# A change to a kernel

A Trainium2 kernel in raw Bass. Each change is traced through the code before it is run; then its result is given, and at the end why.

## The inputs

The reference program's inputs, by name, type and shape:

~~~text
x: float32 [4, 512, 256]
cond_1024: float32 [4, 256]
L0_cond_W_z: float32 [256, 256]
L0_cond_U_z: float32 [256, 256]
L0_cond_C_z: float32 [256, 256]
L0_cond_b_z: float32 [256]
L0_cond_W_r: float32 [256, 256]
L0_cond_U_r: float32 [256, 256]
L0_cond_C_r: float32 [256, 256]
L0_cond_b_r: float32 [256]
L0_cond_W: float32 [256, 256]
L0_cond_U: float32 [256, 256]
L0_cond_C: float32 [256, 256]
L0_cond_b: float32 [256]
L0_ffn_w_r: float32 [256, 1]
L0_ffn_b_r: float32 [1]
L0_ffn_W1: float32 [256, 1024]
L0_ffn_b1: float32 [1024]
L0_ffn_W2: float32 [1024, 256]
L0_ffn_b2: float32 [256]
L1_cond_gate_w: float32 [768, 4]
L1_cond_gate_b: float32 [4]
L1_cond_time_w: float32 [256, 8]
L1_cond_time_b: float32 [8]
L1_cond_ew1: float32 [4, 256, 1024]
L1_cond_eb1: float32 [4, 1024]
L1_cond_ew2: float32 [4, 1024, 256]
L1_cond_eb2: float32 [4, 256]
L1_cond_sw1: float32 [256, 1024]
L1_cond_sb1: float32 [1024]
L1_cond_sw2: float32 [1024, 256]
L1_cond_sb2: float32 [256]
L1_ffn_wg: float32 [64, 256]
L1_ffn_shared_w1: float32 [1536, 256]
L1_ffn_shared_w2: float32 [256, 768]
L1_ffn_expert_w1: float32 [64, 1536, 256]
L1_ffn_expert_w2: float32 [64, 256, 768]
~~~

## The kernel

This version passes the check below. Parts that the changes do not touch are left out, as marked.

~~~python
from contextlib import ExitStack
import numpy as np
import concourse.bass as bass
from concourse import mybir
F32 = mybir.dt.float32
BF16 = mybir.dt.bfloat16
F16 = mybir.dt.float16
F32R = mybir.dt.float32r
U32 = mybir.dt.uint32
ALU = mybir.AluOpType
ACT = mybir.ActivationFunctionType
AX = mybir.AxisListType
P = 128
B, S, D = 4, 512, 256
# ... lines 15 to 17 left out
KH = HID // P
# ... lines 19 to 21 left out
SPAN = 40
LAST = S // SPAN * SPAN
# ... lines 24 to 44 left out
def up_columns(bank, f, n):
    at = (1 + f % 2) * B * SPAN
    return bank[6 + f // 2 % 2][:, at:at + n]
def block_columns(bank, span, d, n):
    q = (span + 1) % 2 if span + 1 < S // SPAN else span % 2
    return bank[2 * d + q][:, SPAN * KD * B:SPAN * KD * B + n]
def program(nc, A, out):
    with ExitStack() as ctx:
        def sb(name, shape, dt=F32):
            return ctx.enter_context(nc.sbuf_tensor(name, shape, dt))
        def sem(name):
            return ctx.enter_context(nc.semaphore(name))
        bank = [ctx.enter_context(nc.psum_tensor(f"bank{i}", [P, 512], F32)) for i in range(8)]
# ... lines 58 to 60 left out
        ident = sb("ident", [P, P])
        ones = sb("ones", [P, P])
# ... lines 63 to 65 left out
        FF = KD * HID + KH * D
# ... lines 67 to 71 left out
        b1, b2 = sb("b1", [P, KH]), sb("b2", [P, KD])
        W1, W2 = cut(0, KD, HID), cut(KD * HID, KH, D)
        s_up, s_down = sem("ffn_up_loaded"), sem("ffn_down_loaded")
        def load_ffn_up(eng):
            eng.dma_start(b1[:], A["L0_ffn_b1"]).then_inc(s_up, 16)
# ... lines 77 to 88 left out
        def load_gate(eng, raw):
# ... lines 90 to 93 left out
            eng.dma_start(raw[:, 0:KD * HID].rearrange("p (k f) -> p k f", k=KD),
                          A["L1_cond_sw1"].rearrange("(k p) f -> p k f", p=P)).then_inc(s_shared, 16)
            eng.dma_start(raw[:, KD * HID:FF].rearrange("p (f d) -> p f d", f=KH),
# ... lines 97 to 108 left out
        with ExitStack() as weights:
            raw = weights.enter_context(nc.sbuf_tensor("raw", [P, FF], F32))
# ... lines 111 to 113 left out
            blk = early.enter_context(nc.sbuf_tensor("ffn_out", [P, KD, B, S], F32))
            w16_1 = [halves[:, q, 0:KD * HID].rearrange("p (k f) -> p k f", k=KD) for q in range(2)]
            w16_2 = [halves[:, q, KD * HID:FF].rearrange("p (f d) -> p f d", f=KH) for q in range(2)]
            WIDE = B * SPAN
            steps_at, hid16_at = KD * WIDE, 3 * KD * WIDE
            full_at, scale_at = hid16_at + KH * WIDE, hid16_at + (KH + FULLS) * WIDE
            h_steps = raw[:, steps_at:hid16_at].bitcast(F16).rearrange("p (x q t c) -> p x q t c", x=2, q=2, t=SPAN)
            hid16 = raw[:, hid16_at:full_at].bitcast(F16).rearrange("p (x u c) -> p x u c", x=2, u=KH)
            full16 = raw[:, full_at:scale_at].rearrange("p (u c) -> p u c", u=FULLS)
            fsc, silu_c = raw[:, scale_at:scale_at + 18], raw[:, scale_at + 18:scale_at + 18 + KD * B].rearrange("p (k b) -> p k b", k=KD)
            tail = S - LAST
            x_last = raw[:, scale_at + 32:scale_at + 32 + KD * B * tail].rearrange("p (k b t) -> p k b t", k=KD, b=B)
            ffn_sems = [sem(name) for name in ("ffn_hidden_pre", "ffn_hidden_done", "ffn_hidden_high", "ffn_hidden_low", "ffn_block_pre", "ffn_block_done")]
            under = (w16_1, w16_2, h_steps, hid16, full16, blk, x_last, fsc, silu_c, b1, b2)
            gru(nc, sem, A, bank, xT, hist, ident, ones, ones_bf, condT, slot_row, s_x, s_const,
# ... lines 129 to 133 left out
            last_under = (w16_1, w16_2, lambda x, k: h_steps[:, x, LAST // SPAN % 2, 0:tail, k * B:(k + 1) * B],
                          [[hid16[:, x, u, 0:n_last] for u in range(KH)] for x in range(2)],
                          [full16[:, u, 0:n_last] for u in range(FULLS)], blk, x_last, fsc, silu_c, b1, b2)
            dense(nc, sem, A, bank, xT, hist, ident, ones, ones_bf, wr_rep, br,
                  (gw, gb, tw, tb, eb1, eb2), raw, dense_w, parts, last_under, ffn_sems,
# ... lines 139 to 152 left out
                eng.dma_start(ring[u][:], A["ew"][u]).then_inc(s_ew[u], 16)
        def name_rows(pool, to, e, s):
            for c in range(2):
                nc.gpsimd.tensor_copy(to[c][:], tok[c][:, e:e + 1]).then_inc(s, 1)
            pool.wait_ge(s, e * 2 + 2)
        def gather(pool, e):
            u = e % GOT
            name_rows(pool, idx[u], e, s_idx)
            for c in range(2):
                nc.gpsimd.indirect_dma_start(
                    out=got[u][c][:], out_offset=None, in_=ctx_rows[:, :],
                    in_offset=bass.IndirectOffsetOnAxis(ap=idx[u][c][:, 0:1], axis=0)).then_inc(s_got[u], 16)
        base_sems = routing(nc, sem, A, bank, xT, hist, ident, ones, ones_bf, idle_rows, slot_row, (turn, sw1, sw2), s_wg, s_sw, load_experts, gather,
                tok, ctx_rows, out, s_base)
        ring += [sb(f"ring{u}", [P, WROW]) for u in range(AHEAD, RING)]
        experts(nc, sem, A, bank, ident, ring, s_ew, got, last_rows, s_got, gather, name_rows, out, s_base, xT, hist, base_sems)
def gru(nc, sem, A, bank, xT, hist, ident, ones, ones_bf, condT, slot_row, s_x, s_const, load_ffn_up, load_ffn_down, load_next,
        up_loaded, down_loaded, shared_loaded, raw, shared_parts, under, ffn_sems, wr, wr_rep, idle_rows):
    with ExitStack() as own:
        def t(name, shape, dt=F32):
            return own.enter_context(nc.sbuf_tensor(name, shape, dt))
        w16_1, w16_2, h_steps, hid16, full16, blk, x_last, fsc, silu_c, b1, b2 = under
        STARTS = tuple(range(0, S, SPAN))
        LENGTHS = tuple(min(SPAN, S - at) for at in STARTS)
        SPANS = len(STARTS)
        FINAL = SPANS - 1
        EARLY = 2 * SPAN
        C2 = KD * B
        TOP_EXP = STATE_EXP = 14
        EXP_BITS, BIAS, MANTISSA = 0x7f800000, 127, 23
        U = t("U", [P, GATES, KD, D])
        W = t("W", [P, GATES, KD, D])
        Us = t("Us", [P, GATES, 2, KD, D], F16)
        W_part = [t(f"W_part{p}", [P, GATES, KD, D], F32R) for p in range(2)]
        x_part = [t(f"in_part{p}", [P, KD, B, S], F32R) for p in range(2)]
        C = t("C", [P, GATES, KD, D])
        bias_rows = t("bias_rows", [GATES * KD, P])
        bias = t("bias", [P, GATES * KD])
        cond_bias = t("cond_bias", [P, GATES * KD, B])
        vb = t("vb", [P, GATES, KD, B])
        zeros = t("zeros", [P, 512], BF16)
        peak = t("peak", [P, GATES])
        peaks = t("peaks", [GATES, 5])
        scales = t("scales", [GATES, 3 * GATES])
        scale = t("scale", [P, 3 * GATES + 1])
        ring = t("ring", [P, 2 * SEG, C2])
        nz, keep, step_in = t("nz", [P, C2]), t("keep", [P, C2]), t("step_in", [P, C2])
# ... lines 200 to 206 stand in the diff
        rh_low, step_low = t("rh_low", [P, C2, 3], F16), t("step_low", [P, C2, 3], F16)
        r, nz_one = r_h[:, :, 1], nz[:]
        z, cand = z_cand[:, :, 1], z_cand[:, :, 2]
        s_w = [sem(f"input_weights_loaded{g}") for g in range(GATES)]
        s_cw = [sem(f"cond_weights_loaded{g}") for g in range(GATES)]
        s_ct, s_uw = sem("cond_loaded"), sem("recurrent_loaded")
        s_whi, s_wlo = sem("input_weights_high"), sem("input_weights_low")
        s_xhi, s_xlo = sem("inputs_high"), sem("inputs_low")
        s_uhi, s_ulo = sem("recurrent_high"), sem("recurrent_low")
        s_xe, s_id, s_cb = sem("early_inputs_loaded"), sem("identity_loaded"), sem("biases_loaded")
        s_v, s_vb = sem("cond_term_and_biases_turned"), sem("cond_term_scaled")
        s_bias = sem("biases_copied_and_added")
        s_set = sem("constants_set")
        s_peak, s_pt, s_sc = sem("peaks_found"), sem("scale_products"), sem("scale_chain")
        s_scale = sem("scale_spread")
        s_xw, s_first, s_seed = sem("input_product"), sem("first_span_seeded"), sem("span_seeded")
        s_hhi, s_hlo, s_h, s_hr = sem("h_hi"), sem("h_lo"), sem("h_full"), sem("h_beside_r")
        s_rp, s_zp, s_cp = sem("r_pre"), sem("z_pre"), sem("cand_pre")
        s_r, s_z, s_nz, s_c = sem("r_done"), sem("z_done"), sem("one_less_z_done"), sem("cand_done")
        s_rhhi, s_rhlo = sem("rh_hi"), sem("rh_lo")
        s_khi, s_klo, s_k = sem("keep_hi"), sem("keep_lo"), sem("keep_full")
        s_shi, s_slo, s_s = sem("step_hi"), sem("step_lo"), sem("step_full")
        s_zero = sem("factors_set")
        s_hist = sem("hist_copied")
        s_nhi, s_nlo = sem("shared_weights_high"), sem("shared_weights_low")
        s_tz = sem("z_turned")
        s_f1, s_f2, s_f3 = sem("ffn_peaks_found"), sem("ffn_peaks_moved"), sem("ffn_scale_chain")
        s_w16hi, s_w16lo = sem("ffn_weights_high"), sem("ffn_weights_low")
        s_fup, s_gelu, s_fhi, s_flo, s_fdn, s_blk = ffn_sems
        s_silu = sem("cond_silu")
        s_bx = sem("inputs_added_to_block")
        names = (("W_r", "U_r", "C_r", "b_r"), ("W_z", "U_z", "C_z", "b_z"), ("W", "U", "C", "b"))
        PART_OF = ((0, 1), (0,))
        GROUPS = GATES * KD
        TERMS = KD * len(MEET)
        FIRST_HIGH_AT, FIRST_LOW_AT = TERMS + B, (13, 17)
        HIGH_AT, LOW_AT = 4, (7, 8)
        WIDE = B * SPAN
        pre = [[bank[2 * g + q][:, 0:SPAN * C2].rearrange("p (t m b) -> p t m b", t=SPAN, m=KD) for q in range(2)] for g in range(GATES)]
        def product(span, n):
            v = bank[6 + n // GATES][:, n % GATES * WIDE:] if span == 0 else bank[6 + n % 2]
            return v[:, 0:B * LENGTHS[span]].rearrange("p (b t) -> p b t", b=B)
        def pre_of(g, q, jj):
            return pre[g][q][:, jj].rearrange("p m b -> p (m b)")
        def steps_of(v, span):
            return v[:, :, :, STARTS[span]:STARTS[span] + LENGTHS[span]]
        def place(j):
            return j // SPAN, j % SPAN
        def part_of(p, j):
            if j < 0:
                return h_steps[:, p, 1, SPAN - 1]
            return h_steps[:, p, j // SPAN % 2, j % SPAN]
        def columns(span):
# ... lines 260 to 265 stand in the diff
        def ffn_piece(i, n=None):
            c = i % PAIRS
            if i < PAIRS:
                a, z = (c * 2 * P, (c + 1) * 2 * P) if n is None else (c * 2 * P + n * 64, c * 2 * P + (n + 1) * 64)
                return W1_raw[:, :, a:z], w16_1[0][:, :, a:z], w16_1[1][:, :, a:z]
            if n is None:
                return [v[:, 2 * c:2 * c + 2] for v in (W2_raw, w16_2[0], w16_2[1])]
            return [v[:, 2 * c + n // 2, n % 2 * P:(n % 2 + 1) * P] for v in (W2_raw, w16_2[0], w16_2[1])]
        def shared_piece(i, a=0, z=CHUNK):
            return [v[:, i * CHUNK + a:i * CHUNK + z] for v in (raw, shared_parts[0], shared_parts[1])]
        FFN_HIGH_AT = ((0, 28), (0, 29), (0, 34), (0, 35), (0, 39), (1, 2), (1, 3), (1, 5))
        FFN_LOW_AT = [(0, at) for at in range(29, 40)] + [(1, at) for at in (0, 1, 2, 3, 4, 5, 6, 9, 10, 15, 16, 21, 22, 27, 27, 28, 28, 33, 33, 34, 35)]
        BUSY = (2, 3, 4, 5, 10, 11, 16, 17, 22, 23, 28, 29, 34, 35, 38, 39)
        BUSY_FINAL = (1, 2, 3, 4, 5, 6, 7, 8, 9, 10, 12, 13, 20, 25, 26)
        SHARED_HIGH_AT = [(span, SPAN - 1) for span in range(3, 11)]
        SHARED_LOW_AT = [(span, at) for span in range(4, 12) for at in range(LOWS)]
        GELU_AT = (10, 11, 16, 17, 22, 23, 28, 29)
        SPLIT_AT = ((11, 12), (13, 14), (17, 18), (19, 20), (23, 24), (25, 26), (29, 30), (31, 32))
        BLOCK_AT, CLEAR_AT = (2, 3), (34, 35)
        GELU_FINAL_AT = (3, 4, 6, 7, 9, 10, 12, 13)
        SPLIT_FINAL_AT = ((4, 5), (6, 7), (8, 9), (10, 11), (12, 13), (14, 15), (16, 17), (18, 19))
        BLOCK_FINAL_AT, CLEAR_FINAL_AT, BLOCK_LAST_AT = (1, 2), (5, 8), (25, 26)
        ADD_BLOCK_AT, ADD_STATE_AT = (36, 37), (38, 39)
        ADD_BLOCK_FINAL_AT, ADD_STATE_FINAL_AT = (20, 21), (22, 23)
        ADD_BLOCK_LAST_AT, ADD_STATE_LAST_AT, KEEP_LAST_AT = (27, 28), (29, 30), 20
        UP_TERMS = [(k, w, 0) for k in range(KD) for w in range(2)] + [(k, 0, 1) for k in range(KD)]
        DOWN_TERMS = [(f, d, i) for f in range(KH) for d in range(KD) for i in range(len(MEET))]
        BEHIND_R = {36: [(5, 0, 0), (5, 0, 1)], 37: [(5, 0, 2), (6, 0, 0)], 38: [(6, 0, 1), (6, 0, 2)], 39: [(7, 0, 0), (7, 0, 1)]}
        AT_END = [(5, 1, 2), (6, 1, 0), (6, 1, 1), (6, 1, 2), (7, 1, 0), (7, 1, 1), (7, 1, 2), (7, 0, 2)]
        LAST_OF = {5: (5, 0, 2), 6: (6, 0, 2), 7: (7, 0, 2)}
        IN_ORDER = DOWN_TERMS[:5 * TERMS] + [(5, 1, 0), (5, 1, 1)]
        def state_group_at(j):
            for g in range(S // SEG - 1):
                at = (g + 1) * SEG
                while at % SPAN in (BUSY if at < FINAL * SPAN else BUSY_FINAL):
                    at += 1
                assert at < (g + 2) * SEG
                if at == j:
                    return g
            return None
        def up_products(window, jj):
            if window == FINAL:
                return (range(4 * jj, 4 * jj + 2), range(4 * jj + 2, 4 * jj + 4)) if jj < 12 else ((), ())
            return (), range(2 * jj, 2 * jj + 2) if jj < 4 * TERMS else ()
        def down_products(window, jj):
            if window == FINAL:
                n = 4 * (jj - 12)
                return (DOWN_TERMS[n:n + 2], DOWN_TERMS[n + 2:n + 4]) if 12 <= jj < 24 else ((), ())
# ... lines 314 to 323 left out
        with nc.Block() as block:
# ... lines 325 to 343 left out
            def _(act):
# ... lines 345 to 348 left out
                act.dma_start(ident[:], A["ident"]).then_inc(s_id, 16)
# ... lines 350 to 367 left out
                def gelu(F):
# ... lines 369 to 373 left out
                    nc.scalar.activation(full16[:, F % FULLS, 0:n], up_columns(bank, f, n), ACT.Gelu,
                                         scale=fsc[:, 9:10], bias=b1[:, f:f + 1]).then_inc(s_gelu, 1)
# ... lines 376 to 383 left out
                def ffn_scalar(window, jj):
                    if (window, jj) == (FINAL, KEEP_LAST_AT):
                        nc.scalar.activation(x_last, xT[:, :, :, LAST:S], ACT.Copy)
                    if window == FINAL:
                        if jj in GELU_FINAL_AT:
                            gelu((window - 1) * KH + GELU_FINAL_AT.index(jj))
# ... lines 390 to 396 left out
                    else:
                        if window >= 1 and jj in GELU_AT:
                            gelu((window - 1) * KH + GELU_AT.index(jj))
# ... lines 400 to 404 left out
                    if (window, jj) in FFN_HIGH_AT:
                        i = FFN_HIGH_AT.index((window, jj))
# ... lines 407 to 411 left out
                    if (window, jj) in SHARED_HIGH_AT:
                        i = SHARED_HIGH_AT.index((window, jj))
# ... lines 414 to 455 left out
            def _(pool):
                nc.gpsimd.memset(zeros[:], 0.0).then_inc(s_set, 1)
                nc.gpsimd.memset(ones[:], 1.0).then_inc(s_set, 1)
# ... lines 459 to 463 left out
            def _(dve):
# ... lines 465 to 485 left out
                for g in range(GATES):
                    last = nc.vector.tensor_reduce(peak[:, g:g + 1], U[:, g].rearrange("p k e -> p (k e)"), AX.X, ALU.max,
# ... lines 488 to 492 left out
                nc.vector.tensor_copy(bias[:], bank[1][:, GATES * C2:GATES * C2 + GATES * KD]).then_inc(s_bias, 1)
                dve.wait_ge(s_bias, 1)
                nc.vector.tensor_tensor(cond_bias[:], bank[1][:, 0:GATES * C2].rearrange("p (n b) -> p n b", b=B),
                                        bias[:].unsqueeze(2).to_broadcast([P, GATES * KD, B]), ALU.add).then_inc(s_bias, 1)
                dve.wait_ge(s_pt, 1)
                nc.vector.tensor_reduce(peaks[:, 0:1], bank[5][0:GATES, 0:P], AX.X, ALU.max).then_inc(s_sc, 1)
                dve.wait_ge(s_sc, 1)
                nc.vector.tensor_scalar(peaks[:, 0:1], peaks[:, 0:1], 1e-20, None, ALU.max).then_inc(s_sc, 1)
                dve.wait_ge(s_sc, 2)
                bits = peaks[:].bitcast(U32)
                nc.vector.tensor_scalar(bits[:, 1:2], bits[:, 0:1], EXP_BITS, None, ALU.bitwise_and).then_inc(s_sc, 1)
                dve.wait_ge(s_sc, 3)
                for c, e in ((2, TOP_EXP), (3, TOP_EXP + STATE_EXP)):
                    nc.vector.tensor_scalar(bits[:, c:c + 1], bits[:, 1:2], -1.0, float((2 * BIAS + e) << MANTISSA),
                                            ALU.mult, ALU.add)
                nc.vector.tensor_scalar(bits[:, 4:5], bits[:, 1:2], float((TOP_EXP + STATE_EXP) << MANTISSA), None,
                                        ALU.subtract).then_inc(s_sc, 1)
                dve.wait_ge(s_sc, 4)
                dve.wait_ge(s_id, 16)
                for c in range(3):
                    last = nc.vector.tensor_scalar(scales[:, c * GATES:(c + 1) * GATES], ident[0:GATES, 0:GATES],
                                                   peaks[:, 2 + c:3 + c], None, ALU.mult)
                last.then_inc(s_sc, 1)
                low_weights(GATES - 1)
                dve.wait_ge(s_pt, 2)
                nc.vector.tensor_copy(scale[:, 0:2 * GATES], bank[3][:, 0:2 * GATES])
                nc.vector.tensor_copy(scale[:, 2 * GATES + 2:3 * GATES], bank[3][:, 2 * GATES + 2:3 * GATES])
                nc.vector.tensor_scalar(scale[:, 2 * GATES:2 * GATES + 2], bank[3][:, 2 * GATES:2 * GATES + 2], 0.5, None, ALU.mult)
                nc.vector.tensor_scalar(scale[:, 3 * GATES:], bank[3][:, 2 * GATES + 1:2 * GATES + 2], -0.5, None, ALU.mult).then_inc(s_scale, 2)
                dve.wait_ge(s_scale, 2)
                dve.wait_ge(s_bias, 2)
                nc.vector.tensor_tensor(vb[:].rearrange("p g m b -> p g (m b)"),
                                        cond_bias[:].rearrange("p (g m) b -> p g (m b)", g=GATES),
                                        scale[:, GATES:2 * GATES].unsqueeze(2).to_broadcast([P, GATES, C2]), ALU.mult).then_inc(s_vb, 1)
                def first_span(n):
                    g, m = n // KD, n % KD
                    dve.wait_ge(s_xw, (n // GATES + 1) * GATES)
                    nc.vector.scalar_tensor_tensor(out=pre[g][0][:, :, m, :].rearrange("p t b -> p b t"), in0=product(0, n),
                                                   scalar=scale[:, GATES + g:GATES + g + 1],
                                                   in1=vb[:, g, m].unsqueeze(2).to_broadcast([P, B, SPAN]),
                                                   op0=ALU.mult, op1=ALU.add).then_inc(s_first, 1)
                dve.wait_ge(s_vb, 1)
                for n in range(GROUPS):
                    first_span(n)
                def low_recurrent(g):
                    dve.wait_ge(s_uhi, g + 1)
                    nc.vector.scalar_tensor_tensor(out=Us[:, g, 1], in0=U[:, g], scalar=scale[:, g:g + 1], in1=Us[:, g, 0],
                                                   op0=ALU.mult, op1=ALU.subtract).then_inc(s_ulo, 1)
                for g in range(GATES - 1):
                    low_recurrent(g)
                def low_part(low, factors, high):
                    return nc.vector.tensor_tensor_scan(low[:].rearrange("p c s -> p (c s)"), factors[:].rearrange("p c s -> p (c s)"),
# ... lines 545 to 597 stand in the diff
                    n = columns(F // KH)
                    high, low, whole = hid16[:, 0, F % KH, 0:n], hid16[:, 1, F % KH, 0:n], full16[:, F % FULLS, 0:n]
                    if part == 0:
                        if F == 0:
                            dve.wait_ge(s_f3, 8)
                        dve.wait_ge(s_gelu, F + 1)
                        if F >= KH:
                            dve.wait_ge(s_fdn, F + 1 - KH)
                        nc.vector.tensor_scalar(high, whole, fsc[:, 13:14], None, ALU.mult).then_inc(s_fhi, 1)
                    else:
                        dve.wait_ge(s_fhi, F + 1)
                        nc.vector.scalar_tensor_tensor(out=low, in0=whole, scalar=fsc[:, 13:14], in1=high,
                                                       op0=ALU.mult, op1=ALU.subtract).then_inc(s_flo, 1)
                def add_to_block(span, d):
                    dve.wait_ge(s_blk, 2 * KD * span + d + 1)
                    v = steps_of(blk, span)[:, d]
                    nc.vector.tensor_tensor(v, v, steps_of(xT, span)[:, d], ALU.add).then_inc(s_bx, 1)
                def add_state(span, d):
                    dve.wait_ge(s_bx, span * KD + d + 1)
                    dve.wait_ge(s_hist, -(-(STARTS[span] + LENGTHS[span]) // SEG))
                    v = steps_of(xT, span)[:, d]
                    nc.vector.tensor_tensor(v, v, steps_of(hist, span)[:, d], ALU.add)
                def layer_sums(window, jj):
                    for d in range(KD):
                        if window == FINAL:
                            if jj == ADD_BLOCK_FINAL_AT[d]:
                                add_to_block(window - 2, d)
                            if jj == ADD_STATE_FINAL_AT[d]:
                                add_state(window - 2, d)
                            if jj == ADD_BLOCK_LAST_AT[d]:
                                add_to_block(window - 1, d)
                            if jj == ADD_STATE_LAST_AT[d]:
                                add_state(window - 1, d)
                        elif window >= 2:
                            if jj == ADD_BLOCK_AT[d]:
                                add_to_block(window - 2, d)
                            if jj == ADD_STATE_AT[d]:
                                add_state(window - 2, d)
                def ffn_vector(window, jj):
                    layer_sums(window, jj)
                    if window == 0:
                        scale_step(fsc.bitcast(U32), jj)
                    for f in range(KH):
                        for part in range(2):
                            if window == FINAL and jj == SPLIT_FINAL_AT[f][part]:
                                split_hidden((window - 1) * KH + f, part)
                            if 1 <= window < FINAL and jj == SPLIT_AT[f][part]:
# ... lines 645 to 653 left out
                    if (window, jj) in SHARED_LOW_AT:
                        i, n = SHARED_LOW_AT.index((window, jj)) // LOWS, SHARED_LOW_AT.index((window, jj)) % LOWS
# ... lines 656 to 667 left out
                for j in range(S):
# ... lines 669 to 708 left out
                    if span + 2 < SPANS and jj in lows:
                        dve.wait_ge(s_xhi, span + 2)
                        low_inputs(span + 2, (lows.index(jj),))
# ... lines 712 to 715 left out
            def _(pe):
# ... lines 717 to 744 left out
                for g in range(GATES):
                    pe.wait_ge(s_cw[g], 16)
                    for m in range(KD):
                        at = (g * KD + m) * B
                        for k in range(KD):
                            last = nc.tensor.matmul(bank[1][:, at:at + B], C[:, g, k, m * P:(m + 1) * P], condT[:, k],
                                                    start=(k == 0), stop=(k == KD - 1), skip_group_check=True)
# ... lines 752 to 754 left out
                nc.tensor.matmul(bank[1][:, GATES * C2:GATES * C2 + GATES * KD], bias_rows[:], ident[0:GATES * KD, 0:GATES * KD],
                                 start=True, stop=True, skip_group_check=True).then_inc(s_v, 1)
# ... lines 757 to 759 left out
                def recur(g, q, jj, x, part):
                    for m in range(KD):
                        for k in range(KD):
                            for p in PART_OF[part]:
                                last = nc.tensor.matmul(pre[g][q][:, jj, m, :], Us[:, g, p, k, m * P:(m + 1) * P],
                                                        x[part][:, k * B:(k + 1) * B],
                                                        start=False, stop=False, skip_group_check=True)
                    return last
                def ffn_up(window, n):
# ... lines 769 to 775 left out
                    last = nc.tensor.matmul(up_columns(bank, f, columns(span)), w16_1[w][:, k, f * P:(f + 1) * P],
                                            h_steps[:, x, span % 2, 0:LENGTHS[span], k * B:(k + 1) * B],
                                            start=(i == 0 and window == FINAL), stop=(i == TERMS - 1), skip_group_check=True)
                    if i == TERMS - 1:
                        last.then_inc(s_fup, 1)
                def ffn_down(window, f, d, i):
# ... lines 782 to 789 left out
                    last = nc.tensor.matmul(block_columns(bank, span, d, columns(span)), w16_2[w][:, f, d * P:(d + 1) * P],
                                            hid16[:, x, F % KH, 0:columns(span)],
                                            start=False, stop=False, skip_group_check=True)
# ... lines 793 to 804 left out
                nc.tensor.transpose(bank[5][0:GATES, 0:P], peak[:], ident[:]).then_inc(s_pt, 1)
                pe.wait_ge(s_sc, 5)
                nc.tensor.matmul(bank[3][:, 0:3 * GATES], ones[0:GATES, :], scales[:], start=True, stop=True).then_inc(s_pt, 1)
                pe.wait_ge(s_vb, 1)
                pe.wait_ge(s_scale, 2)
                clear(1)
                pe.wait_ge(s_first, GROUPS)
                for s_ in (s_rp, s_zp, s_cp):
                    pe.sem_inc(s_, 1)
                for span in range(SPANS):
                    q = span % 2
                    ahead = list(input_product(span + 1)) if span + 1 < SPANS else []
                    for jj in range(LENGTHS[span]):
                        m = STARTS[span] + jj + 1
                        if m == 2:
                            pe.wait_ge(s_ulo, 1)
                        if m > 1:
                            pe.wait_ge(s_shi, m)
                            recur(0, q, jj, step, 0)
                            pe.wait_ge(s_slo, m)
                            recur(0, q, jj, step, 1).then_inc(s_rp, 1)
                        if m == 2:
                            pe.wait_ge(s_ulo, 2)
                        if m > 1:
                            state = [part_of(p, STARTS[span] + jj - 1) for p in range(2)]
                            pe.wait_ge(s_hhi, m)
                            recur(1, q, jj, state, 0)
                            pe.wait_ge(s_hlo, m)
                            recur(1, q, jj, state, 1).then_inc(s_zp, 1)
                        (up_beside_z, up_later), (down_beside_z, down_later) = up_products(span, jj), down_products(span, jj)
                        if jj < len(ahead):
                            if jj == 0:
                                pe.wait_ge(s_xlo, (span + 1) * KD)
                            ahead[jj]()
                        if span:
                            for n in up_beside_z:
                                ffn_up(span, n)
                            if down_beside_z and span < FINAL:
                                pe.wait_ge(s_r, m)
                            for f, d, i in down_beside_z:
                                ffn_down(span, f, d, i)
                        if m == 2:
                            pe.wait_ge(s_ulo, 3)
                        if m > 1:
                            pe.wait_ge(s_rhhi, m)
                            recur(2, q, jj, reset, 0)
                            pe.wait_ge(s_rhlo, m)
                            recur(2, q, jj, reset, 1).then_inc(s_cp, 1)
                        if span:
                            for n in up_later:
                                ffn_up(span, n)
                            if down_later and span < FINAL:
# ... lines 857 to 862 stand in the diff
                                pe.wait_ge(s_seed, (span + 1) * GROUPS * B)
                            pe.wait_ge(s_khi, m)
                            recur(0, nq, njj, kept, 0)
                            pe.wait_ge(s_klo, m)
# ... lines 867 to 880 stand in the diff
            return own.enter_context(nc.sbuf_tensor(name, shape, dt))
        gw, gb, tw, tb, b1, b2 = context
        w16_1, w16_2, h16, hid16, full16, blk, x_last, fsc, silu_c, fb1, fb2 = under
        UP = KD * HID
        PIECES = raw.shape[1] // S
        w1 = [[v[:, 0:UP].rearrange("p (k f) -> p k f", k=KD) for v in q] for q in parts]
        w2 = [[v[:, UP:].rearrange("p (f d) -> p f d", f=KH) for v in q] for q in parts]
        ws = work[:, 0:S]
        mask = work[:, S:2 * S].bitcast(U32)
        ge = work[:, 2 * S:4 * S].bitcast(BF16).rearrange("p (j t) -> p j t", t=S)
        xs = [t(f"x_part{p}", [P, KD, B, S], F32R) for p in range(2)]
        hid = [t(f"hid_part{p}", [P, KH, S], F32R) for p in range(2)]
        full = t("hid_full", [P, 2, S])
        tmp = t("tmp", [P, KD, S])
        wcol = t("wcol", [P, S // P])
        sums = t("sums", [P, 3, KD, B])
        gate_in = t("gate_in", [P, 3, KD, B])
        mod = t("mod", [B, 2 * NE0])
        lg = t("lg", [B, 3, NE0])
        sm = t("sm", [B, 8])
        score = t("score", [B, 8])
        top = t("top", [B, 8])
        idx = t("idx", [B, 8], U32)
        idxf = t("idxf", [B, TOP0])
        wk = t("wk", [B, TOP0])
        off = t("off", [B, TOP0, 2])
        ck = t("ck", [B, TOP0, 3])
        ckd = t("ckd", [B, B, TOP0, 3])
        coef = t("coef", [P, B, TOP0, 3])
        s_tup, s_tf, s_thi, s_tlo, s_tdn, s_tblk = ffn_sems
        s_sp, s_s = sem("scores_pre"), sem("scores_done")
        s_tp, s_t = sem("scores_turned"), sem("score_cols")
        s_ge, s_cnt, s_m = sem("compared"), sem("counted"), sem("mask_done")
        s_bx, s_y = sem("last_sums"), sem("layer0_done")
        s_ew = [sem(f"expert_loaded{k}") for k in range(TOP0)]
        s_g = sem("gate_chain")
        s_gin, s_gp, s_ex = sem("gate_in_done"), sem("gate_pre"), sem("gate_exp")
        s_idx, s_ckd, s_cf = sem("experts_chosen"), sem("coef_rows"), sem("coef_spread")
        s_coef = sem("coef_done")
        s_xhi, s_xlo = sem("x_high"), sem("x_low")
        s_whi, s_wlo = sem("weights_high"), sem("weights_low")
        s_fp, s_f, s_flo = sem("hidden_pre"), sem("hidden_done"), sem("hidden_low")
        s_dp, s_d = sem("block_pre"), sem("block_done")
        s_add = sem("block_added")
        GATE_STEPS = 6
        up = (bank[2], bank[3], bank[4], bank[7])
        CHOSEN = B
        at, n_last, tail_up, tail_acc = last_span
        before = S // SPAN * KH
# ... lines 930 to 933 left out
        with nc.Block() as block:
            @block.sync
            def _(sp):
                sp.wait_ge(s_idx, 1)
                for n in range(B * TOP0):
# ... lines 939 to 945 left out
                    sp.dma_start(raw[:, 0:UP].rearrange("p (k f) -> p k f", k=KD),
                                 A["L1_cond_ew1"][one].rearrange("o (k p) f -> p (o k) f", p=P)).then_inc(s_ew[k], 16)
                    sp.dma_start(raw[:, UP:].rearrange("p (f d) -> p f d", f=KH),
                                 A["L1_cond_ew2"][one].rearrange("o (f p) d -> p (o f) d", p=P)).then_inc(s_ew[k], 16)
                    sp.dma_start(b1[:, u], A["L1_cond_eb1"][one].rearrange("o p f -> p (o f)")).then_inc(s_ew[k], 16)
# ... lines 951 to 954 left out
            def _(pe):
# ... lines 956 to 961 left out
                def turn_scores(b):
                    pe.wait_ge(s_s, b + 1)
                    for j in range(S // P):
                        last = nc.tensor.transpose(bank[1][:, j * P:(j + 1) * P], ws[:, j * P:(j + 1) * P], ident[:])
# ... lines 966 to 971 left out
                def tail_up_tile(f):
                    if f >= 4:
                        pe.wait_ge(s_tf, before + f - 3)
                    for i in range(KD * len(MEET)):
                        k, (w, x) = i // len(MEET), MEET[i % len(MEET)]
                        last = nc.tensor.matmul(tail_up(f), w16_1[w][:, k, f * P:(f + 1) * P], h16(x, k),
                                                start=(i == 0), stop=(i == KD * len(MEET) - 1), skip_group_check=True)
                    last.then_inc(s_tup, 1)
                def tail_down(f):
                    pe.wait_ge(s_tlo, before + f + 1)
                    for d in range(KD):
                        for w, x in MEET:
                            last = nc.tensor.matmul(tail_acc(d), w16_2[w][:, f, d * P:(d + 1) * P], hid16[x][f],
                                                    start=(f == 0 and w == 0 and x == 0), stop=(f == KH - 1 and x == 1),
                                                    skip_group_check=True)
# ... lines 987 to 1014 left out
                def gate():
# ... lines 1016 to 1018 left out
                    nc.tensor.matmul(bank[1][0:B, 0:2 * NE0], ones[0:1, 0:B], tb[:], start=False, stop=True).then_inc(s_gp, 1)
# ... lines 1020 to 1022 left out
                    nc.tensor.matmul(bank[0][0:B, 0:NE0], ones[0:1, 0:B], gb[:], start=False, stop=True).then_inc(s_gp, 1)
# ... lines 1024 to 1050 left out
                nc.tensor.matmul(bank[1][:, 0:B * TOP0 * 3], ones[0:B, :],
# ... lines 1052 to 1063 left out
            def _(act):
# ... lines 1065 to 1088 left out
                def split(b, k):
                    act.wait_ge(s_ew[k], b * 64 + 64)
                    for i in range(PIECES):
                        piece = slice(i * S, (i + 1) * S)
                        nc.scalar.activation(parts[place(k)][0][:, piece], raw[:, piece], ACT.Copy).then_inc(s_whi, 1)
# ... lines 1094 to 1107 left out
                for b in range(B):
                    for f in range(KH):
                        hidden(b, f, b1[:, 0])
# ... lines 1111 to 1132 left out
                for n in range(B * TOP0):
                    b, k = n // TOP0, n % TOP0
                    m = CHOSEN + n
                    for f in range(KH):
                        hidden(m, f, b1[:, 1 + k])
# ... lines 1138 to 1144 left out
            def _(dve):
# ... lines 1146 to 1190 left out
                dve.wait_ge(s_tblk, S // SPAN * 2 * KD)
# ... lines 1192 to 1196 left out
                def split(b, k):
                    for i in range(PIECES):
                        piece = slice(i * S, (i + 1) * S)
                        dve.wait_ge(s_whi, expert(b, k) * PIECES + (i + 1))
                        nc.vector.tensor_tensor(parts[place(k)][1][:, piece], raw[:, piece],
# ... lines 1202 to 1225 left out
                for f in range(KH):
# ... lines 1227 to 1232 left out
                    if f in (4, 5, 6):
                        a, z = REGIONS[f - 4]
                        last = nc.vector.tensor_reduce(sums[:, f - 4], xT[:, :, :, a:z], AX.X, ALU.add)
# ... lines 1236 to 1250 left out
                nc.vector.tensor_reduce(sm[:, 0:1], lg[:, 1], AX.X, ALU.max, negate=True).then_inc(s_g, 1)
# ... lines 1252 to 1258 left out
                chain(nc.vector.tensor_reduce(sm[:, 3:4], top[:, 0:TOP0], AX.X, ALU.add))
# ... lines 1260 to 1269 left out
                for b in range(B):
                    last = nc.vector.tensor_scalar(ckd[:, b].rearrange("q k r -> q (k r)"),
                                                   ck[:].rearrange("q k r -> q (k r)"), ident[0:B, b:b + 1], None, ALU.mult)
# ... lines 1273 to 1296 left out
def routing(nc, sem, A, bank, xT, hist, ident, ones, ones_bf, idle_rows, slot_row, weights, s_wg, s_w, load_next, gather, tok, ctx_rows, out, s_out):
    with ExitStack() as own:
        def t(name, shape, dt=F32):
            return own.enter_context(nc.sbuf_tensor(name, shape, dt))
# ... lines 1301 to 1316 left out
        before = t("before", [P, 1])
# ... lines 1318 to 1341 left out
        with nc.Block() as block:
# ... lines 1343 to 1364 left out
            def _(pe):
                pe.wait_ge(s_wg, 16)
                for i in range(TILES):
# ... lines 1368 to 1371 left out
                    for k in range(KD):
                        last = nc.tensor.matmul(bank[i % 4][:, k * P:k * P + P + NE], hist[:, k, b, o:o + P], turn[:, k],
                                                start=(k == 0), stop=(k == KD - 1), skip_group_check=True)
                    last.then_inc(s_rt, 1)
                def turn_base(b):
                    pe.wait_ge(s_sum, b + 1)
                    for j in range(BT):
                        for k in range(KD):
                            last = nc.tensor.transpose(down[j // 2][:, (j % 2) * D + k * P:(j % 2) * D + (k + 1) * P],
                                                       xT[:, k, b, j * P:(j + 1) * P], ident[:])
# ... lines 1382 to 1384 left out
                for b in range(B):
                    pe.wait_ge(s_xlo, b + 1)
                    for f in range(KF):
# ... lines 1388 to 1401 left out
                        if b == B - 1 and f == 2:
                            pe.wait_ge(s_ot, 1)
                            nc.tensor.transpose(bank[6][:, 0:P], order[:, 1, 0:P], ident[:])
                            nc.tensor.transpose(bank[7][0:CAP - P, 0:P], order[:, 1, P:CAP], ident[:]).then_inc(s_ot, 1)
                    for d in range(KD):
# ... lines 1407 to 1414 left out
                        if b == 0 and d == 0:
                            pe.wait_ge(s_dense, GROUPS)
                            for j in range(HALF):
                                last = nc.tensor.transpose(bank[6 + j // 4][:, (j % 4) * P:(j % 4 + 1) * P],
                                                           left[:, 2 * j:2 * j + 2].rearrange("p h e -> p (h e)"), ident[:])
# ... lines 1420 to 1503 left out
            def _(dve):
# ... lines 1505 to 1512 left out
                for g in range(GROUPS):
                    dve.wait_ge(s_rc, (g + 1) * GT)
                    logits = rows[:, of[g], P:P + NE]
                    chain(nc.vector.tensor_reduce(st[:, 0, of[g]], logits, AX.X, ALU.max))
                    nc.vector.tensor_tensor(left[:, of[g]], logits, spread(0, g), ALU.subtract).then_inc(s_lg, 1)
                for g in range(GROUPS):
                    dve.wait_ge(s_ex, g + 1)
                    chain(nc.vector.tensor_reduce(st[:, 1, of[g]], gates[:, of[g]], AX.X, ALU.add))
# ... lines 1521 to 1528 left out
                    nc.vector.tensor_reduce(st[:, 0, of[g]], top8[:, of[g]], AX.X, ALU.add)
# ... lines 1530 to 1539 left out
                chain(nc.vector.tensor_tensor_scan(cum[:], ones[:, 0:1].to_broadcast([P, TH]), maskT, 0.0, ALU.mult, ALU.add))
# ... lines 1541 to 1565 left out
def experts(nc, sem, A, bank, ident, ring, s_w, got, last_rows, s_got, gather, name_rows, out, s_base, xT, hist, base_sems):
# ... lines 1567 to 1570 left out
    with ExitStack() as own:
        def t(name, shape, dt=F32):
            return own.enter_context(nc.sbuf_tensor(name, shape, dt))
# ... lines 1574 to 1597 left out
        with nc.Block() as block:
# ... lines 1599 to 1634 left out
            def _(pe):
                def turn_in(e):
                    pe.wait_ge(s_got[e % GOT], (e // GOT + 1) * 32)
                    for k in range(KD):
                        last = nc.tensor.transpose(turned_in[e % 2][:, k], got[e % GOT][0][:, k * (P + NE):k * (P + NE) + P], ident[:])
                    last.then_inc(s_tin, 1)
                def turn_base(h):
# ... lines 1642 to 1645 left out
                    for j in range(2 * h, 2 * h + 2):
                        for k in range(KD):
                            last = nc.tensor.transpose(bank[7][:, j % 2 * D + k * P:j % 2 * D + (k + 1) * P],
                                                       xT[:, k, B - 1, j * P:(j + 1) * P], ident[:])
                    last.then_inc(s_bt, 1)
                def turn_out(e):
                    pe.wait_ge(s_ye, e + 1)
                    pe.wait_ge(s_xe, NE)
                    for c, (a, z) in enumerate(CAPS):
                        for k in range(KD):
                            last = nc.tensor.transpose(turned_out[e % 2][c][:, k * P:(k + 1) * P], ye[e % 2][:, k, a:z], ident[:])
# ... lines 1657 to 1750 left out
def _layout(inputs):
# ... lines 1752 to 1767 left out
    a["ident"] = np.eye(P, dtype=np.float32)
# ... lines 1769 to 1784 left out
~~~

## The check

Each version is built for the chip and then run in the instruction-level simulator with its race detector on. The run must end, and the outputs must be finite and agree with the reference within bounds. A version can fail by a data race, a semaphore race, a deadlock, NaN or inf, wrong values, a read of memory that it has not written, or a refusal by the build. The simulator fills memory that was never written with NaN and refuses most reads of bytes that still belong to an earlier tile.

## Change 1, to the kernel above

~~~diff
--- before.py
+++ after.py
@@ -200,7 +200,7 @@
         keep_part = t("keep_part", [P, 2, C2], F16)
         tz, lift = t("tz", [P, C2]), t("lift", [P, 1])
         half_c, turn_c = t("half_c", [P, KD, B]), t("turn_c", [P, KD, B])
-        peak4, peak3 = t("peak4", [P, 3, 4]), t("peak3", [P, 3])
+        peak4, peak3 = t("peak4", [P, 3, 8]), t("peak3", [P, 3])
         fpeak, fdiag = t("fpeak", [3, 1]), t("fdiag", [3, 3])
         r_h, z_cand = t("r_h", [P, C2, 3]), t("z_cand", [P, C2, 3])
         rh_high, step_high = t("rh_high", [P, C2, 3], F16), t("step_high", [P, C2, 3], F16)
@@ -260,6 +260,8 @@
             return B * LENGTHS[span]
         CHUNK, LOWS = 512, 4
         LOW = CHUNK // LOWS
+        HALF_CHUNK = CHUNK // 2
+        W2_PEAKS_AT = (11, 12, 14, 15, 16, 18, 19, 20)
         PAIRS = KH // 2
         W1_raw = raw[:, 0:KD * HID].rearrange("p (k f) -> p k f", k=KD)
         W2_raw = raw[:, KD * HID:].rearrange("p (f d) -> p f d", f=KH)
@@ -545,53 +547,53 @@
                                                         high[:].rearrange("p c s -> p (c s)"), 0.0, ALU.mult, ALU.subtract)
                 def peak_of(v, c, n):
                     dve.wait_ge(v[0], v[1])
-                    nc.vector.tensor_reduce(peak4[:, c, n:n + 1], raw[:, (c * 4 + n) * CHUNK:(c * 4 + n + 1) * CHUNK], AX.X, ALU.max,
+                    nc.vector.tensor_reduce(peak4[:, c, n:n + 1], raw[:, (c * 8 + n) * HALF_CHUNK:(c * 8 + n + 1) * HALF_CHUNK], AX.X, ALU.max,
                                             apply_absolute_value=True).then_inc(s_f1, 1)
                 def scale_step(bits, jj):
-                    if 3 <= jj < 7:
+                    if 3 <= jj < 11:
                         peak_of(up_loaded, 0, jj - 3)
-                    if jj == 7:
-                        nc.vector.tensor_reduce(peak4[:, 2], b1[:].rearrange("p (n a) -> p n a", n=4), AX.X, ALU.max,
+                    if jj == 21:
+                        nc.vector.tensor_reduce(peak4[:, 2], b1[:].rearrange("p (n a) -> p n a", n=8), AX.X, ALU.max,
                                                 apply_absolute_value=True).then_inc(s_f1, 1)
-                    if jj in (11, 12, 14, 15):
-                        peak_of(down_loaded, 1, (11, 12, 14, 15).index(jj))
-                    if jj == 16:
-                        dve.wait_ge(s_f1, 9)
+                    if jj in W2_PEAKS_AT:
+                        peak_of(down_loaded, 1, W2_PEAKS_AT.index(jj))
+                    if jj == 21:
+                        dve.wait_ge(s_f1, 17)
                         nc.vector.tensor_reduce(peak3[:], peak4[:], AX.X, ALU.max).then_inc(s_f1, 1)
-                    if jj == 18:
+                    if jj == 22:
                         dve.wait_ge(s_f2, 1)
                         nc.vector.tensor_reduce(fpeak[:], bank[5][0:3, SPAN * C2:SPAN * C2 + P], AX.X, ALU.max).then_inc(s_f3, 1)
                         dve.wait_ge(s_f3, 1)
                         nc.vector.tensor_scalar(fpeak[:], fpeak[:], 1e-20, None, ALU.max).then_inc(s_f1, 1)
-                    if jj == 19:
-                        dve.wait_ge(s_f1, 11)
+                    if jj == 23:
+                        dve.wait_ge(s_f1, 19)
                         nc.vector.tensor_scalar(fdiag[:], ident[0:3, 0:3], fpeak[:, 0:1], None, ALU.mult).then_inc(s_f1, 1)
-                    if jj == 22:
+                    if jj == 24:
                         dve.wait_ge(s_f2, 2)
                         nc.vector.tensor_copy(fsc[:, 0:3], bank[5][:, SPAN * C2 + P:SPAN * C2 + P + 3]).then_inc(s_f3, 1)
-                    if jj == 23:
+                    if jj == 25:
                         dve.wait_ge(s_f3, 2)
                         nc.vector.tensor_scalar(bits[:, 3:6], bits[:, 0:3], EXP_BITS, None, ALU.bitwise_and).then_inc(s_f3, 1)
-                    if jj == 24:
+                    if jj == 26:
                         dve.wait_ge(s_f3, 3)
                         nc.vector.tensor_scalar(bits[:, 6:8], bits[:, 3:5], -1.0, float((2 * BIAS + TOP_EXP) << MANTISSA),
                                                 ALU.mult, ALU.add).then_inc(s_f3, 1)
                         nc.vector.tensor_scalar(bits[:, 9:10], bits[:, 3:4], float((TOP_EXP + STATE_EXP) << MANTISSA), None,
                                                 ALU.subtract)
-                    if jj == 25:
+                    if jj == 27:
                         nc.vector.tensor_scalar(bits[:, 16:17], bits[:, 4:5], float(TOP_EXP << MANTISSA), None, ALU.subtract)
                         nc.vector.scalar_tensor_tensor(out=fsc[:, 11:12], in0=fsc[:, 3:4], scalar=float(D), in1=fsc[:, 5:6],
                                                        op0=ALU.mult, op1=ALU.add).then_inc(s_f3, 1)
-                    if jj == 26:
+                    if jj == 28:
                         dve.wait_ge(s_f3, 5)
                         nc.vector.tensor_scalar(bits[:, 12:13], bits[:, 11:12], EXP_BITS, None, ALU.bitwise_and).then_inc(s_f3, 1)
-                    if jj == 27:
+                    if jj == 29:
                         dve.wait_ge(s_f3, 6)
                         nc.vector.tensor_scalar(bits[:, 13:14], bits[:, 12:13], -1.0, float((2 * BIAS + TOP_EXP - 1) << MANTISSA),
                                                 ALU.mult, ALU.add)
                         nc.vector.tensor_scalar(bits[:, 15:16], bits[:, 12:13], float((TOP_EXP - 1) << MANTISSA), None,
                                                 ALU.subtract).then_inc(s_f3, 1)
-                    if jj == 28:
+                    if jj == 30:
                         dve.wait_ge(s_f3, 7)
                         nc.vector.tensor_tensor(fsc[:, 17:18], fsc[:, 15:16], fsc[:, 16:17], ALU.mult).then_inc(s_f3, 1)
                 def split_hidden(F, part):
@@ -857,6 +859,14 @@
                                 pe.wait_ge(s_tz, m)
                             for f, d, i in down_later:
                                 ffn_down(span, f, d, i)
+                        if span == 0 and jj == 22:
+                            pe.wait_ge(s_f1, 18)
+                            nc.tensor.matmul(bank[5][0:3, SPAN * C2:SPAN * C2 + P], peak3[:], ident[:], start=False, stop=False,
+                                             skip_group_check=True).then_inc(s_f2, 1)
+                        if span == 0 and jj == 24:
+                            pe.wait_ge(s_f1, 20)
+                            nc.tensor.matmul(bank[5][:, SPAN * C2 + P:SPAN * C2 + P + 3], ones[0:3, :], fdiag[:], start=False, stop=False,
+                                             skip_group_check=True).then_inc(s_f2, 1)
                         nq, njj = (q, jj + 1) if jj < LENGTHS[span] - 1 else (1 - q, 0)
                         if 1 < m < S:
                             if njj == 0:
@@ -867,14 +877,6 @@
                             recur(0, nq, njj, kept, 1)
                         if m == S:
                             keep_busy(nc, bank[5], ones_bf, idle_rows[:], 4)
-                        if span == 0 and jj == 17:
-                            pe.wait_ge(s_f1, 10)
-                            nc.tensor.matmul(bank[5][0:3, SPAN * C2:SPAN * C2 + P], peak3[:], ident[:], start=False, stop=False,
-                                             skip_group_check=True).then_inc(s_f2, 1)
-                        if span == 0 and jj == 20:
-                            pe.wait_ge(s_f1, 12)
-                            nc.tensor.matmul(bank[5][:, SPAN * C2 + P:SPAN * C2 + P + 3], ones[0:3, :], fdiag[:], start=False, stop=False,
-                                             skip_group_check=True).then_inc(s_f2, 1)
 def dense(nc, sem, A, bank, xT, hist, ident, ones, ones_bf, wr_rep, br, context, raw, work, parts, under, ffn_sems, last_span, s_gate, load_next, idle_rows):
     with ExitStack() as own:
         def t(name, shape, dt=F32):
~~~

### Trace

1. The diff, hunk by hunk.
 - `peak4` grows from `[P, 3, 4]` to `[P, 3, 8]`.
 - `HALF_CHUNK = 256` and the eight-entry `W2_PEAKS_AT` are added.
 - `peak_of` now reads 256 columns of `raw` per call.
 - `scale_step`: W1 peaks run at jj 3..10, W2 peaks at `W2_PEAKS_AT`, and the b1 peak and `peak3` at 21. The later chain sits at 22..30, with new `s_f1` thresholds 17 and 19.
 - PE: the two scale matmuls into `bank[5]` leave the end of jj 17 and 20. They now stand in jj 22 and 24, between the candidate/FFN products and the `kept` products, with waits `s_f1` 18 and 20.

2. Ranges in `raw`. `GELU_AT` has one entry per f, so KH = 8 and HID = 1024; each weight takes 2048 columns. For c = 0, n = 0 reads 0:256, n = 4 reads 1024:1280 and n = 7 reads 1792:2048. For c = 1, n = 0 reads (8)*256 = 2048 and n = 7 ends at 16*256 = 4096 = FF. Both halves are covered exactly once and nothing goes past the end.

3. Is every `peak4` element written before `peak3` reads it? Rows 0 and 1 take n = 0..7 from `jj - 3` over 3..10 and from the eight distinct indices of `W2_PEAKS_AT`. Row 2 takes `b1[:].rearrange("p (n a) -> p n a", n=8)`, which is [P, 8, 1], reduced over X to [P, 8]. All 24 are written, and a run length of one is an ordinary reduce. The absolute value is kept. `b1` comes with `up_loaded`, which the vector engine waited for from jj 3 on, so the later b1 read is covered.

4. `s_f1` by count. W1 peaks bring it to 8 and W2 peaks to 16 at jj 20. At jj 21 the b1 reduce makes 17, `dve.wait_ge(s_f1, 17)` passes and `peak3` makes 18. At jj 22 the clamp of `fpeak` makes 19. At jj 23 the wait for 19 passes and `fdiag` makes 20. The PE waits are 18 and 20. The code order puts b1 before the 17 wait within jj 21, so that wait does not block itself. All increments come from one engine, so no other writer can meet a threshold.

5. `s_f3` by count. jj 22 makes 1, jj 24 makes 2, jj 25 waits 2 and makes 3, jj 26 waits 3 and makes 4, jj 27 makes 5, jj 28 waits 5 and makes 6, jj 29 waits 6 and makes 7, jj 30 waits 7 and makes 8. At jj 27 the inputs `bits[:, 4:5]`, `fsc[:, 3:4]` and `fsc[:, 5:6]` come from increment 3, waited for at jj 26. The order of producers is the old one. The Trainium skill's VectorE page says a same-engine read after write needs a semaphore; each such pair here has its wait.

6. Does the delay to jj 30 pass a reader of `fsc`? `FFN_HIGH_AT` begins at (0, 28) on the scalar engine and `FFN_LOW_AT` at (0, 29) on the vector engine. The weight scales, columns 6 and 7, are ready with increment 4, now at jj 26. No vector wait shown asks for 4, while that increment sits precisely on the write of 6:8. This fits a reader that needs only those columns. The wait in lines 407 to 411 is left out. A wait for 8 there could stall jj 28 against jj 30, but the printed lines do not show one. `split_hidden` waits for 8 in window 1, after jj 30. The printed part of this question closes.

7. Can PE at jj 22 and the vector engine block each other? PE has m = 23 and has passed `s_shi`, `s_slo`, `s_hhi`, `s_hlo`, `s_rhhi` and `s_rhlo` at 23. It then waits for `s_f1` 18, from vector iteration 21. That iteration can finish with PE's earlier outputs. The vector engine at jj 22 waits for `s_f2` 1. PE gives it before it waits for `s_khi` 23, so `ffn_vector` may stand either before or after the keep work of that iteration. It must stand after the two rh writes. Its call site is in lines 712 to 715, left out. The same shape holds at jj 24 with `s_f1` 20 and `s_f2` 2. In the old placement the matmul came after `kept` and the read one or two iterations later; the new one has no such slack but comes earlier inside the iteration. A cycle would need a call before rh, which no printed line shows.

8. Bank 5 contents. `pre[2][1]` takes columns 0:320 of bank 5; the products take 320:448 and 448:451, disjoint and within 512. `start=False` relies on `clear(1)`, issued earlier on the same PE queue. The matmuls precede every span-1 candidate product. Between them PE works in banks 0, 2 and 4 for q = 0 and in banks 6 and 7 for the input product.

9. Does seeding of span 1 now meet bank 5? `ahead` holds one matmul per jj. With TERMS = 6 and six groups, as the `TERMS = KD * len(MEET)` line suggests, groups end at jj 5, 11, 17, 23, 29 and 35. Bank 5 belongs to g = 2, groups 4 and 5, which cannot be seeded before jj 29. The new matmuls are at 22 and 24 and the bank 5 reads at vector jj 22 and 24. The seed depends on a PE product at jj 29, which stands behind `s_shi` 30 from the vector engine, later than its jj 24 read. The PSUM page's rule against two engines in one bank and quadrant is therefore kept by a chain of waits.

10. PE and vector in bank 5 with each other. The reduce at jj 22 waits for `s_f2` 1. PE's next bank 5 write, at jj 24, waits for `s_f1` 20, which follows that reduce through `s_f3` 1 and the clamp. The copy at jj 24 waits for `s_f2` 2, and PE does not write the bank again in span 0. No overlap remains.

11. Operands and space. `peak3[:]` is [128, 3] against `ident`, output 3 x 128; `ones[0:3, :]` against `fdiag` [3, 3] gives 128 x 3. Both are the moved instructions with unchanged shapes. `peak4` grows by 48 bytes per partition; the total cannot be formed. The extra W2 peaks read `raw` up to jj 20, before the low-part work that runs into window 1, so no reload can precede them.

12. Forecast: counts, ranges and bank order all agree. The riskiest new access is the vector read of bank 5 at jj 22, in the same iteration as its matmul. `pe.wait_ge(s_f1, 18)` with `.then_inc(s_f2, 1)` before the `s_khi` wait closes it, provided the unseen call stands after the rh writes. What risk remains is a hang from that placement or from the unseen scalar wait. A pass is expected.

Verdict before the run: it passes the check (chance of passing: 80 in 100).

### Result

The version passed the check.

## Why change 1 passed

A near version failed with a data race:

~~~text
RaceCondition: Single-core race (core 0)
READ(b1) without proper synchronization with prior op WRITE(b1) that updates ffn_up_loaded to 16, but this READ only waited on ffn_up_loaded >= 0. The prior op is SDMA packets on HWDGE queue of SP (qSPDynamicHW) engines 0,1,2,3,4,5,6,7,8,9,10,11,12,13,14,15 (#9 on engine 0).
Prior Instruction I-61 :  SP DMACopy out=[dt.float32@b1_set:[[8, 128], [1, 8]]] in=[dt.float32@in_L0_ffn_b1_set:[[8, 128], [1, 8]]] queue=qSPDynamicHW mode=Copy oob_is_err=True cce_op=AluOpType.bypass single_packet=False ant_dge_precooked=True  update:S[ffn_up_loaded]+=16
[cut]
~~~

From that version to this one:

~~~diff
--- before.py
+++ after.py
@@ -553,5 +553,5 @@
                     if 3 <= jj < 11:
                         peak_of(up_loaded, 0, jj - 3)
-                    if jj == 2:
+                    if jj == 21:
                         nc.vector.tensor_reduce(peak4[:, 2], b1[:].rearrange("p (n a) -> p n a", n=8), AX.X, ALU.max,
                                                 apply_absolute_value=True).then_inc(s_f1, 1)
~~~

The easiest break was the read of `b1`. The b1 reduce carries no wait of its own. At `jj == 21` it follows, on the vector queue, `peak_of(up_loaded, 0, jj - 3)`, whose `dve.wait_ge(v[0], v[1])` runs from jj 3 to 10. In the kernel before the change the same waits, at jj 3 to 6, protected it at `jj == 7`.

The near version read `b1` at `jj == 2`, one iteration before the first such wait. The message says so: `READ(b1)` "only waited on ffn_up_loaded >= 0", while I-61, the SP DMA that writes `b1`, raises that semaphore by 16. The Trainium skill's DMA page gives the rule: only the full increment means the data has landed. The value in `up_loaded` is not printed; the pass shows that the checker accepts it as covering `b1`.

The counts hold as well. Eight W1 peaks, eight W2 peaks and b1 make 17 before `dve.wait_ge(s_f1, 17)`, and `peak3` makes the 18 that PE awaits. Moving the b1 reduce to jj 2 leaves that total at 17, so the threshold alone would not expose the early read. On PE, `.then_inc(s_f2, 1)` now precedes the `s_khi` wait, so the vector read of bank 5 in the same iteration can be met.

The trace in hindsight. Step 3 decided it: b1 is read after the vector engine's `up_loaded` waits, and that is what the near version lacked. Steps 4 and 5 recount correctly: 17, 18, 19, 20 on `s_f1` and 1 to 8 on `s_f3`.

Step 6 rested on the left-out scalar wait, step 7 on the left-out `ffn_vector` call site, step 8 on the unseen body of `clear`, and steps 9 and 10 on unseen seeding and clearing code. The pass settles these for the simulator; a chip was not run. The last step named bank 5 as the riskiest access, whereas the near run failed on b1, which step 3 had closed in one sentence.

To carry over. When a reduce with no wait of its own is moved within a schedule of steps, find the earlier wait on the same engine that covers its DMA-loaded input, and check that the new slot still comes after it; an unchanged semaphore total does not show this.
